# A change to a kernel

A Trainium2 kernel in raw Bass. Each change is traced through the code before it is run; then its result is given, and at the end why.

## The inputs

From the reference program:

~~~python
kernel_name = 'mk_adj_preln_d1_adj_r2_6c22e1'
~~~

The reference program's inputs, by name, type and shape:

~~~text
x: float32 [4096, 128]
adj: float32 [4096, 4096]
L0_gnn_v_node_feats: float32 [4096, 128]
L0_gnn_uv_W1: float32 [128, 128]
L0_gnn_uv_b1: float32 [128]
L0_gnn_uv_W2: float32 [128, 128]
L0_gnn_uv_b2: float32 [128]
L0_gnn_uv_W3: float32 [128, 128]
L0_gnn_uv_b3: float32 [128]
L0_gnn_vu_W1: float32 [128, 128]
L0_gnn_vu_b1: float32 [128]
L0_gnn_vu_W2: float32 [128, 128]
L0_gnn_vu_b2: float32 [128]
L0_gnn_vu_W3: float32 [128, 128]
L0_gnn_vu_b3: float32 [128]
~~~

## The kernel

This version passes the check below.

~~~python
import concourse.bass as bass
from concourse import mybir
from contextlib import ExitStack
F32 = mybir.dt.float32
F32R = mybir.dt.float32r
ALU = mybir.AluOpType
ACT = mybir.ActivationFunctionType
P = 128
KT = 4
B = KT * P
RAW = 4
SPLIT = 5
LAG = 2
AHEAD = 2
TUNE = (1.3, 3.0, 5.0, 0.5)
SLOPE = 0.01
EPS = 1e-5
LAST = 5
def sweep_blocks(NB):
    def first_sweep(i):
        upper = [(i, j, 1, None) for j in range(i + 1, NB)]
        lower = [(i, j, 1, 2) for j in range(i)]
        row = []
        while upper or lower:
            if upper:
                row.append(upper.pop(0))
            if lower and (len(lower) > 1 or not upper):
                row.append(lower.pop(0))
        return row + [(i, i, 1, 2)]
    blocks = [(i, j, 1, None) for j in range(2, NB) for i in (0, 1)]
    blocks += [(0, 1, 1, None), (1, 1, 1, 2), (0, 0, 1, 2), (1, 0, 1, 2)]
    for i in range(2, NB):
        blocks += first_sweep(i)
    for p in (2, 4):
        up = [(i, j, p, p + 1) for i in range(NB - 2, -1, -1) for j in range(NB - 1, i, -1)]
        down = [(i, j, p + 1, p + 2 if p + 2 <= LAST else None) for i in range(NB) for j in range(i + 1)]
        up.insert(0, up.pop(2))
        down.insert(0, down.pop(2))
        blocks += up + down
    return blocks
def plan(blocks, NB):
    PRODUCT, LAYER, TO_LAYER1, TO_NEXT, TO_Y = 2.6, 0.9, TUNE[0], TUNE[1], TUNE[2]
    LOAD, SPLIT_TIME, EARLY = 2.92, 2.6, TUNE[3]
    need, rows, seen = {}, {}, {}
    for t, (i, j, p, q) in enumerate(blocks):
        for kind, r in (("lead", p), ("trail", q)):
            if r:
                need[(r, i)] = need.get((r, i), 0) + 1
                rows[(kind, r, i)] = rows.get((kind, r, i), 0) + 1
    known = {(0, j): 4.0 + 4.0 * ((j - 2) % NB) for j in range(NB)}
    order, jobs, waiting, splits = [], [], [], {}
    slot, ready, loaded = {}, {}, []
    groups, open_groups = {}, {"lead": [], "trail": []}
    bank_free = {"lead": [(0, None), (1, None)], "trail": [(0, None), (1, None)]}
    todo = {("lead", t) for t in range(len(blocks))} | {("trail", t) for t in range(len(blocks)) if blocks[t][3]}
    done = set()
    layer_done = [0, 0, 0]
    now = 0.0
    arriving = []
    def take_slot(k, at):
        t = len(slot)
        if t == len(blocks):
            return
        start = max(loaded[-1] if loaded else 2.0, ready[t - RAW] + 2.0 if t >= RAW else 0.0)
        loaded.append(start + LOAD)
        ready[t] = max(loaded[-1], at, ready[t - 1] if t else 0.0) + SPLIT_TIME
        slot[t] = k
        arriving.append((max(at, loaded[t]), t))
    def put_splits():
        while arriving and (arriving[0][0] <= now + EARLY or ready[arriving[0][1]] <= now + 0.1):
            splits.setdefault(len(order) - 1, []).append(arriving.pop(0)[1])
    def key_of(kind, t):
        i, _, p, q = blocks[t]
        return (kind, p if kind == "lead" else q, i)
    def when(kind, t):
        key = key_of(kind, t)
        y = (key[1] - 1, blocks[t][1])
        if t not in slot or ready[t] > now or y not in known or (kind == "trail" and ("lead", t) not in done):
            return None
        if key not in groups and not bank_free[kind]:
            return None
        if need[key[1:]] == 1 and len(jobs) > layer_done[0]:
            return None
        return max(known[y], ready[t])
    def product(kind, t):
        nonlocal now
        key = key_of(kind, t)
        if key not in groups:
            groups[key] = bank_free[kind].pop(0)
        put_splits()
        todo.discard((kind, t))
        done.add((kind, t))
        order.append((kind, t))
        now += PRODUCT
        rows[key] -= 1
        need[key[1:]] -= 1
        if rows[key] == 0:
            bank_free[kind].append((groups[key][0], key))
            if need[key[1:]] == 0:
                jobs.append((key[1], key[2], kind, t))
                waiting.append([now + TO_LAYER1, 1, len(jobs) - 1])
        if kind == "trail" or not blocks[t][3]:
            take_slot(slot[t], now)
    for k in range(SPLIT):
        take_slot(k, 0.0)
    while todo or waiting:
        able = [w for w in waiting if w[1] == 3 or layer_done[w[1]] >= w[2]]
        able = [w for w in able if layer_done[w[1] - 1] == w[2]]
        due = [w for w in able if w[0] <= now]
        if due:
            w = min(due, key=lambda w: w[2])
            waiting.remove(w)
            put_splits()
            now += LAYER
            order.append((f"layer{w[1]}", w[2]))
            layer_done[w[1] - 1] += 1
            if w[1] < 3:
                waiting.append([now + TO_NEXT, w[1] + 1, w[2]])
            else:
                known[jobs[w[2]][:2]] = now + TO_Y
            continue
        leads = [("lead", t) for t in range(len(blocks)) if ("lead", t) in todo and t in slot]
        trails = [("trail", t) for t in range(len(blocks)) if ("trail", t) in todo and ("lead", t) in done]
        times = {e: when(*e) for e in leads + trails}
        go_lead = [e for e in leads if times[e] is not None and times[e] <= now]
        go_trail = [e for e in trails if times[e] is not None and times[e] <= now]
        if go_trail and (not go_lead or len(trails) > LAG):
            product(*go_trail[0])
        elif go_lead:
            product(*go_lead[0])
        else:
            later = [t for t in list(times.values()) + [w[0] for w in able] if t is not None]
            now = max(now + 0.05, min([t for t in later if t > now] + [now + 0.2]))
    plan.time = now
    return order, jobs, splits, slot, groups
def build(nc, x, adj_blocks, weights, biases, out):
    NB = adj_blocks.shape[0]
    N = NB * B
    blocks = sweep_blocks(NB)
    order, jobs, splits, slot, groups = plan(blocks, NB)
    job_of = {(p, i): m for m, (p, i, _, _) in enumerate(jobs)}
    product_no, last_use = {}, {}
    for kind, a in order:
        if kind in ("lead", "trail"):
            product_no[(kind, a)] = len(product_no) + 1
            last_use[a] = product_no[(kind, a)]
    before_in_slot, holder = {}, {}
    for t in range(len(blocks)):
        before_in_slot[t] = holder.get(slot[t])
        holder[slot[t]] = t
    def row_of(kind, t):
        return (kind, blocks[t][2 if kind == "lead" else 3], blocks[t][0])
    first, last = {}, {}
    for e in product_no:
        first.setdefault(row_of(*e), e)
        last[row_of(*e)] = e
    job_end = {(kind, t): m for m, (_, _, kind, t) in enumerate(jobs)}
    saves = [e for e in product_no if last[row_of(*e)] == e and e not in job_end]
    assert all(kind == "trail" for kind, _ in saves)
    save_no = {e: n + 1 for n, e in enumerate(saves)}
    saved_as = {row_of(*e)[1:]: n for e, n in save_no.items()}
    with ExitStack() as ctx:
        def sbuf(name, shape, dt=F32):
            return ctx.enter_context(nc.sbuf_tensor(name, shape, dt))
        def psum(name):
            return ctx.enter_context(nc.psum_tensor(name, [P, B], F32))
        def sem(name):
            return ctx.enter_context(nc.semaphore(name))
        raw = [sbuf(f"raw{k}", [P, KT * B]) for k in range(RAW)]
        a_hi = [sbuf(f"a_hi{k}", [P, KT * B], F32R) for k in range(SPLIT)]
        a_lo = [sbuf(f"a_lo{k}", [P, KT * B], F32R) for k in range(SPLIT)]
        y_hi = [sbuf(f"y_hi{g}", [P, N], F32R) for g in range(2)]
        y_lo = [sbuf(f"y_lo{g}", [P, N], F32R) for g in range(2)]
        partial = [sbuf(f"partial{i}", [P, B]) for i in range(NB)]
        x0 = sbuf("x0", [P, B])
        h1 = sbuf("h1", [P, B])
        h2 = sbuf("h2", [P, B])
        yv = sbuf("yv", [P, B])
        w_sb = [[sbuf(f"w{s}{n}", [P, P]) for n in range(3)] for s in range(2)]
        b_sb = [[sbuf(f"b{s}{n}", [P, 1]) for n in range(2)] for s in range(2)]
        b3_sb = [sbuf(f"b3_{s}", [P, P]) for s in range(2)]
        stats = sbuf("stats", [P, KT, 6])
        moments = sbuf("moments", [P, NB * KT, 2])
        std = sbuf("std", [P, NB * KT])
        rstd = sbuf("rstd", [P, NB * KT])
        shift = sbuf("shift", [P, NB * KT])
        bank = {"lead": [psum(f"lead{k}") for k in range(2)],
                "trail": [psum(f"trail{k}") for k in range(2)]}
        ps1, ps2, ps3 = psum("ps1"), psum("ps2"), psum("ps3")
        weights_landed = sem("weights_landed")
        x_landed = [sem(f"x_landed{j}") for j in range(NB)]
        raw_landed = [sem(f"raw_landed{k}") for k in range(RAW)]
        hi_ready = sem("hi_ready")
        lo_ready = sem("lo_ready")
        products = sem("products")
        saved = sem("saved")
        x0_ready = sem("x0_ready")
        layer_done = [sem(f"layer{n + 1}_done") for n in range(3)]
        bias1_done = sem("bias1_done")
        bias2_done = sem("bias2_done")
        h1_ready = sem("h1_ready")
        h2_ready = sem("h2_ready")
        bias3_done = sem("bias3_done")
        relu3_done = sem("relu3_done")
        y_hi_ready = sem("y_hi_ready")
        y_ready = sem("y_ready")
        norm_step = sem("norm_step")
        var_ready = sem("var_ready")
        std_ready = sem("std_ready")
        rstd_ready = sem("rstd_ready")
        scaled = sem("scaled")
        relu_ready = sem("relu_ready")
        y0_hi_ready = sem("y0_hi_ready")
        h_ready = sem("h_ready")
        x_again = [sem(f"x_again{i}") for i in range(NB)]
        out_written = sem("out_written")
        block = ctx.enter_context(nc.Block())
        h_order = []
        for _, j, _, _ in blocks:
            if j not in h_order:
                h_order.append(j)
        assert [b[1] for b in blocks[0:2 * NB:2]] == h_order
        def x_rows(i):
            return x[i * B:(i + 1) * B, :].rearrange("(k p) f -> p k f", p=P)
        def tiles(buf):
            return buf[:, :].rearrange("p (k f) -> p k f", f=P)
        def final(m):
            return jobs[m][0] == LAST
        def y_at(m):
            p, i = jobs[m][:2]
            return (y_hi[p % 2][:, i * B:(i + 1) * B], y_lo[p % 2][:, i * B:(i + 1) * B])
        def splits_before(m):
            return sum(not final(k) for k in range(m))
        def pieces_now(n, pieces):
            if n + 1 == len(order) or order[n + 1][0] in ("lead", "trail"):
                return len(pieces)
            return AHEAD
        @block.sync
        def _(sp):
            def load_weights():
                for s in range(2):
                    for n in range(3):
                        sp.dma_start(w_sb[s][n][:, :], weights[s][n]).then_inc(weights_landed, 16)
                    for n in range(2):
                        sp.dma_start(b_sb[s][n][:, :], biases[s][n].rearrange("(p a) -> p a", a=1))\
                            .then_inc(weights_landed, 16)
                    sp.dma_start(b3_sb[s][:, :], biases[s][2].partition_broadcast(P))\
                        .then_inc(weights_landed, 16)
            for t, (i, j, _, _) in enumerate(blocks):
                if t < NB:
                    sp.dma_start(tiles(partial[h_order[t]]), x_rows(h_order[t])).then_inc(x_landed[h_order[t]], 16)
                if t >= RAW:
                    sp.wait_ge(lo_ready, KT * (t - RAW + 1))
                sp.dma_start(raw[t % RAW][:, :], adj_blocks[i, j, :, :]).then_inc(raw_landed[t % RAW], 16)
                if t == NB:
                    load_weights()
        @block.gpsimd
        def _(pool):
            for n, j in enumerate(h_order):
                pool.wait_ge(rstd_ready, n + 1)
                if n:
                    pool.wait_ge(h_ready, n)
                for k in range(KT):
                    c = n * KT + k
                    ins = pool.tensor_scalar(yv[:, k * P:(k + 1) * P], partial[j][:, k * P:(k + 1) * P],
                                             rstd[:, c:c + 1], shift[:, c:c + 1], ALU.mult, ALU.add)
                ins.then_inc(scaled, 1)
                pool.wait_ge(scaled, n + 1)
                pool.tensor_scalar(yv[:, :], yv[:, :], 0.0, None, ALU.max).then_inc(relu_ready, 1)
                pool.wait_ge(y0_hi_ready, n + 1)
                at = slice(j * B, (j + 1) * B)
                pool.tensor_tensor(y_lo[0][:, at], yv[:, :], y_hi[0][:, at].bitcast(F32), ALU.subtract)\
                    .then_inc(h_ready, 1)
            ends = [m for m in range(len(jobs)) if final(m)]
            def store(m):
                i = jobs[m][1]
                pool.wait_ge(y_ready, m + 1)
                pool.dma_start(out[i * B:(i + 1) * B, :].rearrange("(k p) f -> p k f", p=P),
                               tiles(partial[i])).then_inc(out_written, 16)
            for n, m in enumerate(ends):
                i = jobs[m][1]
                pool.wait_ge(x0_ready, m + 1)
                pool.dma_start(tiles(partial[i]), x_rows(i)).then_inc(x_again[i], 16)
                if n:
                    store(ends[n - 1])
            store(ends[-1])
            pool.wait_ge(out_written, 16 * len(ends))
        @block.scalar
        def _(act):
            def root(n):
                act.wait_ge(var_ready, n + 1)
                at = slice(n * KT, (n + 1) * KT)
                act.activation(std[:, at], std[:, at], ACT.Sqrt).then_inc(std_ready, 1)
            def y0_hi(n):
                j = h_order[n]
                act.wait_ge(relu_ready, n + 1)
                act.activation(y_hi[0][:, j * B:(j + 1) * B], yv[:, :], ACT.Copy).then_inc(y0_hi_ready, 1)
            def split_hi(t, k):
                if t == 0 and k == 0:
                    root(0)
                    root(1)
                    y0_hi(0)
                if k == 0:
                    if before_in_slot[t] is not None:
                        act.wait_ge(products, last_use[before_in_slot[t]])
                    act.wait_ge(raw_landed[t % RAW], 16 * (t // RAW + 1))
                at = slice(k * B, (k + 1) * B)
                act.activation(a_hi[slot[t]][:, at], raw[t % RAW][:, at], ACT.Copy).then_inc(hi_ready, 1)
                n = t // 2
                if t % 2 == 0 and k == 3 and n + 2 < NB:
                    root(n + 2)
                if t % 2 == 1 and k == 1 and n + 1 < NB:
                    y0_hi(n + 1)
            for t in splits[-1]:
                for k in range(KT):
                    split_hi(t, k)
            tail = []
            for n, (kind, a) in enumerate(order):
                m, s = a, 1 - jobs[a][0] % 2 if kind[:5] == "layer" else None
                if kind == "layer1":
                    if m == 0:
                        act.wait_ge(weights_landed, 16 * 12)
                    act.wait_ge(layer_done[0], m + 1)
                    if m >= 1:
                        act.wait_ge(layer_done[1], m)
                    act.activation(h1[:, :], ps1[:, :], ACT.Identity, bias=b_sb[s][0][:, 0:1]).then_inc(bias1_done, 1)
                elif kind == "layer2":
                    act.wait_ge(layer_done[1], m + 1)
                    if m >= 1:
                        act.wait_ge(layer_done[2], m)
                    act.activation(h2[:, :], ps2[:, :], ACT.Identity, bias=b_sb[s][1][:, 0:1]).then_inc(bias2_done, 1)
                elif kind == "layer3" and not final(m):
                    act.wait_ge(relu3_done, m + 1)
                    act.activation(y_at(m)[0], yv[:, :], ACT.Copy).then_inc(y_hi_ready, 1)
                tail += [(t, k) for t in splits.get(n, []) for k in range(KT)]
                now = pieces_now(n, tail)
                for piece in tail[:now]:
                    split_hi(*piece)
                tail = tail[now:]
        @block.vector
        def _(dve):
            step = [0]
            def own(ins):
                step[0] += 1
                ins.then_inc(norm_step, 1)
                dve.wait_ge(norm_step, step[0])
            def leaky_relu(h):
                return dve.scalar_tensor_tensor(out=h[:, :], in0=h[:, :], scalar=SLOPE, in1=h[:, :],
                                                op0=ALU.mult, op1=ALU.max)
            def variance(n):
                j = h_order[n]
                dve.wait_ge(x_landed[j], 16)
                for k in range(KT):
                    ins = dve.bn_stats(stats[:, k, :], partial[j][:, k * P:(k + 1) * P])
                own(ins)
                for k in range(KT):
                    ins = dve.bn_aggr(moments[:, n * KT + k, :], stats[:, k, :])
                own(ins)
                at = slice(n * KT, (n + 1) * KT)
                dve.tensor_scalar(std[:, at], moments[:, at, 1], EPS, None, ALU.add).then_inc(var_ready, 1)
            def scale(n):
                at = slice(n * KT, (n + 1) * KT)
                dve.wait_ge(std_ready, n + 1)
                own(dve.reciprocal(rstd[:, at], std[:, at]))
                dve.scalar_tensor_tensor(out=shift[:, at], in0=moments[:, at, 0], scalar=-1.0,
                                         in1=rstd[:, at], op0=ALU.mult, op1=ALU.mult).then_inc(rstd_ready, 1)
            def split_lo(t, k):
                if t == 0 and k == 0:
                    for n in range(2):
                        variance(n)
                        scale(n)
                dve.wait_ge(hi_ready, KT * t + k + 1)
                at = slice(k * B, (k + 1) * B)
                dve.tensor_tensor(a_lo[slot[t]][:, at], raw[t % RAW][:, at],
                                  a_hi[slot[t]][:, at].bitcast(F32), ALU.subtract).then_inc(lo_ready, 1)
                n = t // 2
                if t % 2 == 0 and k == 1 and n + 2 < NB:
                    variance(n + 2)
                if t % 2 == 1 and k == 1 and n + 2 < NB:
                    scale(n + 2)
            for t in splits[-1]:
                for k in range(KT):
                    split_lo(t, k)
            tail = []
            for n, (kind, a) in enumerate(order):
                if kind in ("lead", "trail"):
                    t, e = a, (kind, a)
                    src = bank[kind][groups[row_of(kind, t)][0]]
                    if e in job_end:
                        m = job_end[e]
                        p, i = jobs[m][:2]
                        dve.wait_ge(products, product_no[e])
                        if m >= 1:
                            dve.wait_ge(layer_done[0], m)
                        if (p, i) in saved_as:
                            dve.wait_ge(saved, saved_as[(p, i)])
                            ins = dve.tensor_tensor(x0[:, :], src[:, :], partial[i][:, :], ALU.add)
                        else:
                            ins = dve.tensor_copy(x0[:, :], src[:, :])
                        ins.then_inc(x0_ready, 1)
                    elif e in save_no:
                        i = blocks[t][0]
                        dve.wait_ge(products, product_no[e])
                        dve.tensor_copy(partial[i][:, :], src[:, :]).then_inc(saved, 1)
                elif kind in ("layer1", "layer2"):
                    m = a
                    h, biased, ready = (h1, bias1_done, h1_ready) if kind == "layer1" else (h2, bias2_done, h2_ready)
                    dve.wait_ge(biased, m + 1)
                    leaky_relu(h).then_inc(ready, 1)
                elif kind == "layer3":
                    m = a
                    p, i = jobs[m][:2]
                    if m == 0:
                        dve.wait_ge(weights_landed, 16 * 12)
                    dve.wait_ge(layer_done[2], m + 1)
                    if m >= 1:
                        dve.wait_ge(y_ready, m)
                    dve.tensor_tensor(tiles(yv), tiles(ps3),
                                      b3_sb[1 - p % 2][:, :].unsqueeze(1).to_broadcast([P, KT, P]),
                                      ALU.add).then_inc(bias3_done, 1)
                    dve.wait_ge(bias3_done, m + 1)
                    leaky_relu(yv).then_inc(relu3_done, 1)
                    if final(m):
                        dve.wait_ge(relu3_done, m + 1)
                        dve.wait_ge(x_again[i], 16)
                        dve.tensor_tensor(partial[i][:, :], partial[i][:, :], yv[:, :], ALU.add)\
                            .then_inc(y_ready, 1)
                    else:
                        hi, lo = y_at(m)
                        dve.wait_ge(y_hi_ready, splits_before(m) + 1)
                        dve.tensor_tensor(lo, yv[:, :], hi.bitcast(F32), ALU.subtract).then_inc(y_ready, 1)
                tail += [(t, k) for t in splits.get(n, []) for k in range(KT)]
                now = pieces_now(n, tail)
                for piece in tail[:now]:
                    split_lo(*piece)
                tail = tail[now:]
        @block.tensor
        def _(pe):
            for kind, a in order:
                if kind in ("lead", "trail"):
                    t, e = a, (kind, a)
                    i, j, p, q = blocks[t]
                    r = p if kind == "lead" else q
                    row = row_of(kind, t)
                    dst = bank[kind][groups[row][0]][:, :]
                    if r == 1:
                        pe.wait_ge(h_ready, h_order.index(j) + 1)
                    else:
                        pe.wait_ge(y_ready, job_of[(r - 1, j)] + 1)
                    if first[row] == e and groups[row][1]:
                        before = last[groups[row][1]]
                        if before in job_end:
                            pe.wait_ge(x0_ready, job_end[before] + 1)
                        else:
                            pe.wait_ge(saved, save_no[before])
                    for k in range(KT):
                        yk = slice((j * KT + k) * P, (j * KT + k + 1) * P)
                        ak = slice(k * B, (k + 1) * B)
                        yh, yl = y_hi[(r - 1) % 2][:, yk], y_lo[(r - 1) % 2][:, yk]
                        ah, al = a_hi[slot[t]][:, ak], a_lo[slot[t]][:, ak]
                        if kind == "lead":
                            pe.wait_ge(lo_ready, KT * t + k + 1)
                        pe.matmul(dst, yh, ah, start=(first[row] == e and k == 0), stop=False)
                        pe.matmul(dst, yh, al, start=False, stop=False)
                        ins = pe.matmul(dst, yl, ah, start=False, stop=(last[row] == e and k == KT - 1))
                    ins.then_inc(products, 1)
                    continue
                m, s = a, 1 - jobs[a][0] % 2
                w = w_sb[s][int(kind[-1]) - 1][:, :]
                if kind == "layer1":
                    if m == 0:
                        pe.wait_ge(weights_landed, 16 * 12)
                    pe.wait_ge(x0_ready, m + 1)
                    if m >= 1:
                        pe.wait_ge(h1_ready, m)
                    pe.matmul(ps1[:, :], w, x0[:, :], start=True, stop=True).then_inc(layer_done[0], 1)
                elif kind == "layer2":
                    pe.wait_ge(h1_ready, m + 1)
                    if m >= 1:
                        pe.wait_ge(h2_ready, m)
                    pe.matmul(ps2[:, :], w, h1[:, :], start=True, stop=True).then_inc(layer_done[1], 1)
                else:
                    pe.wait_ge(h2_ready, m + 1)
                    if m >= 1:
                        pe.wait_ge(bias3_done, m)
                    for k in range(KT):
                        ins = pe.matmul(ps3[:, k * P:(k + 1) * P], h2[:, k * P:(k + 1) * P], w,
                                        start=True, stop=True)
                    ins.then_inc(layer_done[2], 1)
def kernel(x, adj, L0_gnn_v_node_feats, L0_gnn_uv_W1, L0_gnn_uv_b1, L0_gnn_uv_W2, L0_gnn_uv_b2,
           L0_gnn_uv_W3, L0_gnn_uv_b3, L0_gnn_vu_W1, L0_gnn_vu_b1, L0_gnn_vu_W2, L0_gnn_vu_b2,
           L0_gnn_vu_W3, L0_gnn_vu_b3):
    import numpy as np
    import concourse.bacc as bacc
    from concourse.bass_utils import run_bass_kernel_spmd
    x = np.asarray(x)
    nb = x.shape[0] // B
    blocks = np.ascontiguousarray(np.asarray(adj).reshape(nb, B, nb, KT, P).transpose(0, 2, 4, 3, 1)
                                  .reshape(nb, nb, P, KT * B))
    arrays = {"x": x, "adj_blocks": blocks}
    for side, ws in (("uv", (L0_gnn_uv_W1, L0_gnn_uv_W2, L0_gnn_uv_W3)),
                     ("vu", (L0_gnn_vu_W1, L0_gnn_vu_W2, L0_gnn_vu_W3))):
        for n, w in enumerate(ws):
            arrays[f"{side}_w{n + 1}"] = np.asarray(w)
    for side, bs in (("uv", (L0_gnn_uv_b1, L0_gnn_uv_b2, L0_gnn_uv_b3)),
                     ("vu", (L0_gnn_vu_b1, L0_gnn_vu_b2, L0_gnn_vu_b3))):
        for n, b in enumerate(bs):
            arrays[f"{side}_b{n + 1}"] = np.asarray(b)
    nc = bacc.Bacc("TRN2", target_bir_lowering=False, num_devices=1)
    ap = {name: nc.dram_tensor(name, a.shape, mybir.dt.from_np(a.dtype), kind="ExternalInput").ap()
          for name, a in arrays.items()}
    out = nc.dram_tensor("out", x.shape, mybir.dt.from_np(x.dtype), kind="ExternalOutput").ap()
    build(nc, ap["x"], ap["adj_blocks"],
          [[ap[f"{side}_w{n + 1}"] for n in range(3)] for side in ("uv", "vu")],
          [[ap[f"{side}_b{n + 1}"] for n in range(3)] for side in ("uv", "vu")], out)
    return run_bass_kernel_spmd(nc, [arrays], core_ids=[0]).results[0]["out"]
~~~

## The check

Each version is built for the chip and then run in the instruction-level simulator with its race detector on. The run must end, and the outputs must be finite and agree with the reference within bounds. A version can fail by a data race, a semaphore race, a deadlock, NaN or inf, wrong values, a read of memory that it has not written, or a refusal by the build. The simulator fills memory that was never written with NaN and refuses most reads of bytes that still belong to an earlier tile.

## Change 1, to the kernel above

~~~diff
--- before.py
+++ after.py
@@ -10,7 +10,11 @@
 B = KT * P
 RAW = 4
 SPLIT = 5
-LAG = 2
+UP = [(2, 0), (5, 1), (5, 2)]
+DOWN = [(2, 0), (5, 0)]
+LAG = 3
+PARTS = 2
+W = B // PARTS
 AHEAD = 2
 TUNE = (1.3, 3.0, 5.0, 0.5)
 SLOPE = 0.01
@@ -34,8 +38,10 @@
     for p in (2, 4):
         up = [(i, j, p, p + 1) for i in range(NB - 2, -1, -1) for j in range(NB - 1, i, -1)]
         down = [(i, j, p + 1, p + 2 if p + 2 <= LAST else None) for i in range(NB) for j in range(i + 1)]
-        up.insert(0, up.pop(2))
-        down.insert(0, down.pop(2))
+        for a, b in UP:
+            up.insert(b, up.pop(a))
+        for a, b in DOWN:
+            down.insert(b, down.pop(a))
         blocks += up + down
     return blocks
 def plan(blocks, NB):
@@ -222,10 +228,17 @@
         assert [b[1] for b in blocks[0:2 * NB:2]] == h_order
         def x_rows(i):
             return x[i * B:(i + 1) * B, :].rearrange("(k p) f -> p k f", p=P)
-        def tiles(buf):
-            return buf[:, :].rearrange("p (k f) -> p k f", f=P)
+        def tiles(buf, at=slice(0, B)):
+            return buf[:, at].rearrange("p (k f) -> p k f", f=P)
+        parts = [(n + 1, slice(n * W, (n + 1) * W)) for n in range(PARTS)]
         def final(m):
             return jobs[m][0] == LAST
+        ends = [m for m in range(len(jobs)) if final(m)]
+        def store(queue, m):
+            i = jobs[m][1]
+            queue.wait_ge(y_ready, PARTS * (m + 1))
+            queue.dma_start(out[i * B:(i + 1) * B, :].rearrange("(k p) f -> p k f", p=P),
+                            tiles(partial[i])).then_inc(out_written, 16)
         def y_at(m):
             p, i = jobs[m][:2]
             return (y_hi[p % 2][:, i * B:(i + 1) * B], y_lo[p % 2][:, i * B:(i + 1) * B])
@@ -254,37 +267,31 @@
                 sp.dma_start(raw[t % RAW][:, :], adj_blocks[i, j, :, :]).then_inc(raw_landed[t % RAW], 16)
                 if t == NB:
                     load_weights()
+            store(sp, ends[-1])
+            sp.wait_ge(out_written, 16 * len(ends))
         @block.gpsimd
         def _(pool):
-            for n, j in enumerate(h_order):
+            for n, j in enumerate(h_order[1:], 1):
                 pool.wait_ge(rstd_ready, n + 1)
-                if n:
-                    pool.wait_ge(h_ready, n)
+                pool.wait_ge(h_ready, n)
                 for k in range(KT):
                     c = n * KT + k
                     ins = pool.tensor_scalar(yv[:, k * P:(k + 1) * P], partial[j][:, k * P:(k + 1) * P],
                                              rstd[:, c:c + 1], shift[:, c:c + 1], ALU.mult, ALU.add)
                 ins.then_inc(scaled, 1)
-                pool.wait_ge(scaled, n + 1)
+                pool.wait_ge(scaled, n)
                 pool.tensor_scalar(yv[:, :], yv[:, :], 0.0, None, ALU.max).then_inc(relu_ready, 1)
                 pool.wait_ge(y0_hi_ready, n + 1)
                 at = slice(j * B, (j + 1) * B)
                 pool.tensor_tensor(y_lo[0][:, at], yv[:, :], y_hi[0][:, at].bitcast(F32), ALU.subtract)\
                     .then_inc(h_ready, 1)
-            ends = [m for m in range(len(jobs)) if final(m)]
-            def store(m):
-                i = jobs[m][1]
-                pool.wait_ge(y_ready, m + 1)
-                pool.dma_start(out[i * B:(i + 1) * B, :].rearrange("(k p) f -> p k f", p=P),
-                               tiles(partial[i])).then_inc(out_written, 16)
             for n, m in enumerate(ends):
                 i = jobs[m][1]
-                pool.wait_ge(x0_ready, m + 1)
+                pool.wait_ge(x0_ready, PARTS * (m + 1))
                 pool.dma_start(tiles(partial[i]), x_rows(i)).then_inc(x_again[i], 16)
                 if n:
-                    store(ends[n - 1])
-            store(ends[-1])
-            pool.wait_ge(out_written, 16 * len(ends))
+                    store(pool, ends[n - 1])
+            pool.wait_ge(out_written, 16 * (len(ends) - 1))
         @block.scalar
         def _(act):
             def root(n):
@@ -294,11 +301,10 @@
             def y0_hi(n):
                 j = h_order[n]
                 act.wait_ge(relu_ready, n + 1)
-                act.activation(y_hi[0][:, j * B:(j + 1) * B], yv[:, :], ACT.Copy).then_inc(y0_hi_ready, 1)
+                act.activation(y_hi[0][:, j * B:(j + 1) * B], yv[:, :], ACT.Relu).then_inc(y0_hi_ready, 1)
             def split_hi(t, k):
                 if t == 0 and k == 0:
                     root(0)
-                    root(1)
                     y0_hi(0)
                 if k == 0:
                     if before_in_slot[t] is not None:
@@ -307,7 +313,11 @@
                 at = slice(k * B, (k + 1) * B)
                 act.activation(a_hi[slot[t]][:, at], raw[t % RAW][:, at], ACT.Copy).then_inc(hi_ready, 1)
                 n = t // 2
-                if t % 2 == 0 and k == 3 and n + 2 < NB:
+                if (t, k) == (0, 2):
+                    root(1)
+                if (t, k) == (1, 3):
+                    root(2)
+                if t % 2 == 0 and t and k == 3 and n + 2 < NB:
                     root(n + 2)
                 if t % 2 == 1 and k == 1 and n + 1 < NB:
                     y0_hi(n + 1)
@@ -320,18 +330,23 @@
                 if kind == "layer1":
                     if m == 0:
                         act.wait_ge(weights_landed, 16 * 12)
-                    act.wait_ge(layer_done[0], m + 1)
                     if m >= 1:
-                        act.wait_ge(layer_done[1], m)
-                    act.activation(h1[:, :], ps1[:, :], ACT.Identity, bias=b_sb[s][0][:, 0:1]).then_inc(bias1_done, 1)
+                        act.wait_ge(layer_done[1], PARTS * m)
+                    for n1, at in parts:
+                        act.wait_ge(layer_done[0], PARTS * m + n1)
+                        act.activation(h1[:, at], ps1[:, at], ACT.Identity, bias=b_sb[s][0][:, 0:1])\
+                            .then_inc(bias1_done, 1)
                 elif kind == "layer2":
-                    act.wait_ge(layer_done[1], m + 1)
                     if m >= 1:
-                        act.wait_ge(layer_done[2], m)
-                    act.activation(h2[:, :], ps2[:, :], ACT.Identity, bias=b_sb[s][1][:, 0:1]).then_inc(bias2_done, 1)
+                        act.wait_ge(layer_done[2], PARTS * m)
+                    for n1, at in parts:
+                        act.wait_ge(layer_done[1], PARTS * m + n1)
+                        act.activation(h2[:, at], ps2[:, at], ACT.Identity, bias=b_sb[s][1][:, 0:1])\
+                            .then_inc(bias2_done, 1)
                 elif kind == "layer3" and not final(m):
-                    act.wait_ge(relu3_done, m + 1)
-                    act.activation(y_at(m)[0], yv[:, :], ACT.Copy).then_inc(y_hi_ready, 1)
+                    for n1, at in parts:
+                        act.wait_ge(relu3_done, PARTS * m + n1)
+                        act.activation(y_at(m)[0][:, at], yv[:, at], ACT.Copy).then_inc(y_hi_ready, 1)
                 tail += [(t, k) for t in splits.get(n, []) for k in range(KT)]
                 now = pieces_now(n, tail)
                 for piece in tail[:now]:
@@ -344,8 +359,8 @@
                 step[0] += 1
                 ins.then_inc(norm_step, 1)
                 dve.wait_ge(norm_step, step[0])
-            def leaky_relu(h):
-                return dve.scalar_tensor_tensor(out=h[:, :], in0=h[:, :], scalar=SLOPE, in1=h[:, :],
+            def leaky_relu(h, at):
+                return dve.scalar_tensor_tensor(out=h[:, at], in0=h[:, at], scalar=SLOPE, in1=h[:, at],
                                                 op0=ALU.mult, op1=ALU.max)
             def variance(n):
                 j = h_order[n]
@@ -364,19 +379,40 @@
                 own(dve.reciprocal(rstd[:, at], std[:, at]))
                 dve.scalar_tensor_tensor(out=shift[:, at], in0=moments[:, at, 0], scalar=-1.0,
                                          in1=rstd[:, at], op0=ALU.mult, op1=ALU.mult).then_inc(rstd_ready, 1)
+            def first_y0():
+                j = h_order[0]
+                dve.wait_ge(rstd_ready, 1)
+                for k in range(KT):
+                    at = slice(k * P, (k + 1) * P)
+                    ins = dve.tensor_scalar(yv[:, at], partial[j][:, at], rstd[:, k:k + 1], shift[:, k:k + 1],
+                                            ALU.mult, ALU.add)
+                ins.then_inc(relu_ready, 1)
+                dve.wait_ge(y0_hi_ready, 1)
+                at = slice(j * B, (j + 1) * B)
+                dve.scalar_tensor_tensor(out=y_lo[0][:, at], in0=yv[:, :], scalar=0.0,
+                                         in1=y_hi[0][:, at].bitcast(F32), op0=ALU.max, op1=ALU.subtract)\
+                    .then_inc(h_ready, 1)
             def split_lo(t, k):
                 if t == 0 and k == 0:
-                    for n in range(2):
-                        variance(n)
-                        scale(n)
+                    variance(0)
+                    scale(0)
+                    first_y0()
                 dve.wait_ge(hi_ready, KT * t + k + 1)
                 at = slice(k * B, (k + 1) * B)
                 dve.tensor_tensor(a_lo[slot[t]][:, at], raw[t % RAW][:, at],
                                   a_hi[slot[t]][:, at].bitcast(F32), ALU.subtract).then_inc(lo_ready, 1)
                 n = t // 2
-                if t % 2 == 0 and k == 1 and n + 2 < NB:
+                if (t, k) == (0, 0):
+                    variance(1)
+                if (t, k) == (0, 3):
+                    scale(1)
+                if (t, k) == (1, 1):
+                    variance(2)
+                if (t, k) == (2, 0):
+                    scale(2)
+                if t % 2 == 0 and t and k == 1 and n + 2 < NB:
                     variance(n + 2)
-                if t % 2 == 1 and k == 1 and n + 2 < NB:
+                if t % 2 == 1 and t > 1 and k == 1 and n + 2 < NB:
                     scale(n + 2)
             for t in splits[-1]:
                 for k in range(KT):
@@ -391,44 +427,53 @@
                         p, i = jobs[m][:2]
                         dve.wait_ge(products, product_no[e])
                         if m >= 1:
-                            dve.wait_ge(layer_done[0], m)
+                            dve.wait_ge(layer_done[0], PARTS * m)
                         if (p, i) in saved_as:
                             dve.wait_ge(saved, saved_as[(p, i)])
-                            ins = dve.tensor_tensor(x0[:, :], src[:, :], partial[i][:, :], ALU.add)
-                        else:
-                            ins = dve.tensor_copy(x0[:, :], src[:, :])
-                        ins.then_inc(x0_ready, 1)
+                        for _, at in parts:
+                            if (p, i) in saved_as:
+                                ins = dve.tensor_tensor(x0[:, at], src[:, at], partial[i][:, at], ALU.add)
+                            else:
+                                ins = dve.tensor_copy(x0[:, at], src[:, at])
+                            ins.then_inc(x0_ready, 1)
                     elif e in save_no:
                         i = blocks[t][0]
                         dve.wait_ge(products, product_no[e])
                         dve.tensor_copy(partial[i][:, :], src[:, :]).then_inc(saved, 1)
                 elif kind in ("layer1", "layer2"):
                     m = a
-                    h, biased, ready = (h1, bias1_done, h1_ready) if kind == "layer1" else (h2, bias2_done, h2_ready)
-                    dve.wait_ge(biased, m + 1)
-                    leaky_relu(h).then_inc(ready, 1)
+                    h, biased, ready = ((h1, bias1_done, h1_ready) if kind == "layer1"
+                                        else (h2, bias2_done, h2_ready))
+                    for n1, at in parts:
+                        dve.wait_ge(biased, PARTS * m + n1)
+                        leaky_relu(h, at).then_inc(ready, 1)
                 elif kind == "layer3":
                     m = a
                     p, i = jobs[m][:2]
                     if m == 0:
                         dve.wait_ge(weights_landed, 16 * 12)
-                    dve.wait_ge(layer_done[2], m + 1)
                     if m >= 1:
-                        dve.wait_ge(y_ready, m)
-                    dve.tensor_tensor(tiles(yv), tiles(ps3),
-                                      b3_sb[1 - p % 2][:, :].unsqueeze(1).to_broadcast([P, KT, P]),
-                                      ALU.add).then_inc(bias3_done, 1)
-                    dve.wait_ge(bias3_done, m + 1)
-                    leaky_relu(yv).then_inc(relu3_done, 1)
+                        dve.wait_ge(y_ready, PARTS * m)
+                    for n1, at in parts:
+                        dve.wait_ge(layer_done[2], PARTS * m + n1)
+                        dve.tensor_tensor(tiles(yv, at), tiles(ps3, at),
+                                          b3_sb[1 - p % 2][:, :].unsqueeze(1).to_broadcast([P, W // P, P]),
+                                          ALU.add).then_inc(bias3_done, 1)
+                    for n1, at in parts:
+                        dve.wait_ge(bias3_done, PARTS * m + n1)
+                        leaky_relu(yv, at).then_inc(relu3_done, 1)
                     if final(m):
-                        dve.wait_ge(relu3_done, m + 1)
                         dve.wait_ge(x_again[i], 16)
-                        dve.tensor_tensor(partial[i][:, :], partial[i][:, :], yv[:, :], ALU.add)\
-                            .then_inc(y_ready, 1)
+                        for n1, at in parts:
+                            dve.wait_ge(relu3_done, PARTS * m + n1)
+                            dve.tensor_tensor(partial[i][:, at], partial[i][:, at], yv[:, at], ALU.add)\
+                                .then_inc(y_ready, 1)
                     else:
                         hi, lo = y_at(m)
-                        dve.wait_ge(y_hi_ready, splits_before(m) + 1)
-                        dve.tensor_tensor(lo, yv[:, :], hi.bitcast(F32), ALU.subtract).then_inc(y_ready, 1)
+                        for n1, at in parts:
+                            dve.wait_ge(y_hi_ready, PARTS * splits_before(m) + n1)
+                            dve.tensor_tensor(lo[:, at], yv[:, at], hi[:, at].bitcast(F32), ALU.subtract)\
+                                .then_inc(y_ready, 1)
                 tail += [(t, k) for t in splits.get(n, []) for k in range(KT)]
                 now = pieces_now(n, tail)
                 for piece in tail[:now]:
@@ -445,12 +490,10 @@
                     dst = bank[kind][groups[row][0]][:, :]
                     if r == 1:
                         pe.wait_ge(h_ready, h_order.index(j) + 1)
-                    else:
-                        pe.wait_ge(y_ready, job_of[(r - 1, j)] + 1)
                     if first[row] == e and groups[row][1]:
                         before = last[groups[row][1]]
                         if before in job_end:
-                            pe.wait_ge(x0_ready, job_end[before] + 1)
+                            pe.wait_ge(x0_ready, PARTS * (job_end[before] + 1))
                         else:
                             pe.wait_ge(saved, save_no[before])
                     for k in range(KT):
@@ -458,6 +501,8 @@
                         ak = slice(k * B, (k + 1) * B)
                         yh, yl = y_hi[(r - 1) % 2][:, yk], y_lo[(r - 1) % 2][:, yk]
                         ah, al = a_hi[slot[t]][:, ak], a_lo[slot[t]][:, ak]
+                        if r > 1 and k % (W // P) == 0:
+                            pe.wait_ge(y_ready, PARTS * job_of[(r - 1, j)] + k // (W // P) + 1)
                         if kind == "lead":
                             pe.wait_ge(lo_ready, KT * t + k + 1)
                         pe.matmul(dst, yh, ah, start=(first[row] == e and k == 0), stop=False)
@@ -470,23 +515,25 @@
                 if kind == "layer1":
                     if m == 0:
                         pe.wait_ge(weights_landed, 16 * 12)
-                    pe.wait_ge(x0_ready, m + 1)
                     if m >= 1:
-                        pe.wait_ge(h1_ready, m)
-                    pe.matmul(ps1[:, :], w, x0[:, :], start=True, stop=True).then_inc(layer_done[0], 1)
+                        pe.wait_ge(h1_ready, PARTS * m)
+                    for n1, at in parts:
+                        pe.wait_ge(x0_ready, PARTS * m + n1)
+                        pe.matmul(ps1[:, at], w, x0[:, at], start=True, stop=True).then_inc(layer_done[0], 1)
                 elif kind == "layer2":
-                    pe.wait_ge(h1_ready, m + 1)
                     if m >= 1:
-                        pe.wait_ge(h2_ready, m)
-                    pe.matmul(ps2[:, :], w, h1[:, :], start=True, stop=True).then_inc(layer_done[1], 1)
+                        pe.wait_ge(h2_ready, PARTS * m)
+                    for n1, at in parts:
+                        pe.wait_ge(h1_ready, PARTS * m + n1)
+                        pe.matmul(ps2[:, at], w, h1[:, at], start=True, stop=True).then_inc(layer_done[1], 1)
                 else:
-                    pe.wait_ge(h2_ready, m + 1)
                     if m >= 1:
-                        pe.wait_ge(bias3_done, m)
-                    for k in range(KT):
-                        ins = pe.matmul(ps3[:, k * P:(k + 1) * P], h2[:, k * P:(k + 1) * P], w,
-                                        start=True, stop=True)
-                    ins.then_inc(layer_done[2], 1)
+                        pe.wait_ge(bias3_done, PARTS * m)
+                    for n1, at in parts:
+                        pe.wait_ge(h2_ready, PARTS * m + n1)
+                        for k in range(at.start, at.stop, P):
+                            ins = pe.matmul(ps3[:, k:k + P], h2[:, k:k + P], w, start=True, stop=True)
+                        ins.then_inc(layer_done[2], 1)
 def kernel(x, adj, L0_gnn_v_node_feats, L0_gnn_uv_W1, L0_gnn_uv_b1, L0_gnn_uv_W2, L0_gnn_uv_b2,
            L0_gnn_uv_W3, L0_gnn_uv_b3, L0_gnn_vu_W1, L0_gnn_vu_b1, L0_gnn_vu_W2, L0_gnn_vu_b2,
            L0_gnn_vu_W3, L0_gnn_vu_b3):
~~~

### Trace

1. The diff, in order:
- Constants: `UP`, `DOWN`, `LAG = 3`, `PARTS = 2`, `W = 256`. The order of `blocks` in the later sweeps changes.
- `tiles` takes a column range. `parts` is `(1, 0:256)`, `(2, 256:512)`. `store` takes a queue and waits `PARTS * (m + 1)` on `y_ready`.
- SP: issues the last store and waits `out_written`. Pool: starts at `n = 1`, keeps the other stores, and ends on `16 * (len(ends) - 1)`.
- ACT: `y0_hi` uses Relu; roots move. Layers 1 to 3 run in halves on `ps1`, `ps2`, `h1`, `h2`, `yv`.
- DVE: `first_y0` writes `yv` and `y_lo[0]`; variance and scale move. `x0`, leaky relu, the ps3 bias and the y split run in halves.
- PE: `y_ready` waits move inside the k loop; layers issue one matmul per half, layer 3 two.

2. Block order. The first six of `up` become rows NB-3 (nearest), NB-4 (two blocks), NB-2, NB-3, NB-4. Could two lead banks and five slots jam? The first two rows take both banks, but the fifth block closes row NB-3 and returns its bank, so NB-2 can open. In `down`, (2,2) and (1,1) open both banks and (1,0), in the fourth place, closes row 1; then (0,0) opens. Trails of the closed rows then return slots. `plan` admits only ready work, and ACT, DVE and PE all walk the one emitted `order`. No jam shows.

3. First y0. DVE runs `variance(0)`, `scale(0)`, then waits `rstd_ready` 1, so both `rstd` and `shift` are complete. Four `tensor_scalar` calls fill `yv`, and the last raises `relu_ready` to 1. ACT writes `relu(yv)` to `y_hi[0]` and raises `y0_hi_ready`; DVE computes `max(yv, 0) - hi` and raises `h_ready` to 1. Pool at n = 1 waits `rstd_ready` 2 and `h_ready` 1 before it touches `yv`. Its `scaled` wait is 1, matching one increment. The values equal the earlier ones.

4. Can the moved roots lock ACT and DVE? ACT does hi(0,0), (0,1), (0,2), then `root(1)`, which needs `var_ready` 2. DVE gives it after lo(0,0), needing only hi(0,0). `scale(1)` follows lo(0,3) and needs that root. `root(2)` after hi(1,3) needs `variance(2)` after lo(1,1); hi(1,1) came earlier. `scale(2)` after lo(2,0) finds it done. `y0_hi(1)` at (1,1) needs Pool, whose `rstd_ready` 2 comes from `scale(1)`. At t = 2, root 3 matches variance 3, and t = 3 scales it. Every n below NB is covered once; no cycle.

5. Half counts. For m = 0, `x0_ready` goes 1, 2; PE waits 1, 2. For m = 5, `PARTS * m + n1` gives 11 and 12. x0 is rewritten only at `layer_done[0] >= 2m`; ps1 only at `h1_ready >= 2m`; h1 only at `layer_done[1] >= 2m`. The product waits at k = 0 and k = 2 read `2 * job + 1` and `+ 2`: half 0 holds y columns for k = 0, 1, half 1 for k = 2, 3. `y_hi_ready` counts `2 * splits_before(m)`. All agree, by address.

6. The same halves by PSUM bank. PE runs:
`pe.wait_ge(x0_ready, PARTS * m + n1)`
`pe.matmul(ps1[:, at], w, x0[:, at], start=True, stop=True).then_inc(layer_done[0], 1)`
ACT runs `act.wait_ge(layer_done[0], PARTS * m + n1)` and then the activation reading `ps1[:, at]`. `ps1` is [128, 512] fp32, 2 KiB per partition, so both halves lie in one bank. With m = 0, `layer_done[0]` = 1 lets ACT read columns 0:256. Does anything hold PE's second matmul until that read ends? PE's only wait is `x0_ready` 2, which DVE raises from its second copy, without any wait on ACT. `h1_ready` is waited only before the loop, with the previous job's count. Nothing orders PE's write of 256:512 and ACT's read of 0:256. The Trainium skill's PSUM page states that two different engines in one bank and quadrant at once collide even on disjoint columns, with an error and wrong reads. Before the change ACT waited for the one full-bank matmul and PE's next write waited `h1_ready`.

7. Layer 2 has the same pattern: ACT reads ps2 half 0 at `layer_done[1]` = 2m + 1, while PE's second matmul needs only `h1_ready` 2m + 2. In layer 3 DVE reads `tiles(ps3, at)` at `layer_done[2]` = 2m + 1, while PE may still write columns 256:512 of ps3 once `h2_ready` = 2m + 2. Clearing of written-bits by `start=True` does not hurt data, since each matmul is a group of its own; the exposure is simultaneous access.

8. Lead and trail banks: DVE reads both halves of `src` itself, and PE reopens the bank only at `x0_ready` of `PARTS * (job + 1)` or at `saved`. This place is guarded.

9. Stores. `out_written` is now raised by Pool's stores and by SP's last store. Pool's final wait is `16 * (len(ends) - 1)`. Could SP's 16 stand in for one of Pool's? SP waits only `y_ready` of the last job, not Pool's last store, so with one Pool store still in flight the count can reach that value through SP's increment. The wait can be met by different increments. SP's own wait, for the whole total, needs all of them, so output is complete; the ambiguity remains, and it arises at the kernel's end.

10. `partial[i]` reuse: DVE's last half of x0 precedes `x0_ready` 2(m + 1), after which Pool reloads x; DVE adds after `x_again`. Ordered. Operands: halves of fp32 buffers, a `to_broadcast` of [P, 2, P], and Relu on ACT are of kinds already used. No new large buffer appears.

11. Weighing: the unordered bank sharing in ps1 stands at the first layer job and repeats each job in ps1, ps2 and ps3. The ambiguous `out_written` wait stands only at the end. Arithmetic, schedule and capacity look sound. The forecast is a PSUM bank conflict, met at layer 1 of the first job; the semaphore ambiguity is second. The doubt is whether the detector treats disjoint columns of one bank as a conflict.

Verdict before the run: it fails with a data race (chance of passing: 27 in 100).

### Result

The version failed with a data race.

~~~text
PsumBankConflict: PSUM bank conflict (core 0): Activation READ(ps1) and the earlier PE WRITE(ps1) both use PSUM bank 4, partitions 0-31, and nothing orders them: the earlier instruction is PE instruction #182 and engine Activation is only synchronized with PE instructions through #181.
Prior Instruction I-5291 :  PE Matmult wait:S[x0_ready]>=2 out=[dt.float32@ps1_set+256:[[512, 128], [1, 256]]] in=[dt.float32@x0_set+256:[[512, 128], [1, 256]], dt.float32@w00_set:[[128, 128], [1, 128]]] start_tensor_calc=True stop_tensor_calc=True tile_size=(128, 128) tile_position=(0, 0)  update:S[layer1_done]++1
Current Instruction I-689 : ACT Activation wait:S[layer1_done]>=1 out=[dt.float32@h1_set:[[512, 128], [1, 256]]] in=[dt.float32@ps1_set:[[512, 128], [1, 256]], dt.float32@b00_set:[[1, 128], [1, 1]], 1, 0] func=ActivationFunctionType.Identity  update:S[bias1_done]++1
~~~

## Trying a fix

Step 6 found it: PE #182 is the `x0_ready` 2 matmul into ps1 columns 256:512, while Activation's `layer1_done` 1 wait covers only #181. Step 7's ps2 and ps3 reads need the same full-bank wait. Step 9's Pool wait must count every `out_written` increment.

~~~diff
--- before.py
+++ after.py
@@ -292,5 +292,5 @@
                 if n:
                     store(pool, ends[n - 1])
-            pool.wait_ge(out_written, 16 * (len(ends) - 1))
+            pool.wait_ge(out_written, 16 * len(ends))
         @block.scalar
         def _(act):
@@ -334,5 +334,5 @@
                         act.wait_ge(layer_done[1], PARTS * m)
                     for n1, at in parts:
-                        act.wait_ge(layer_done[0], PARTS * m + n1)
+                        act.wait_ge(layer_done[0], PARTS * (m + 1))
                         act.activation(h1[:, at], ps1[:, at], ACT.Identity, bias=b_sb[s][0][:, 0:1])\
                             .then_inc(bias1_done, 1)
@@ -341,5 +341,5 @@
                         act.wait_ge(layer_done[2], PARTS * m)
                     for n1, at in parts:
-                        act.wait_ge(layer_done[1], PARTS * m + n1)
+                        act.wait_ge(layer_done[1], PARTS * (m + 1))
                         act.activation(h2[:, at], ps2[:, at], ACT.Identity, bias=b_sb[s][1][:, 0:1])\
                             .then_inc(bias2_done, 1)
@@ -456,5 +456,5 @@
                         dve.wait_ge(y_ready, PARTS * m)
                     for n1, at in parts:
-                        dve.wait_ge(layer_done[2], PARTS * m + n1)
+                        dve.wait_ge(layer_done[2], PARTS * (m + 1))
                         dve.tensor_tensor(tiles(yv, at), tiles(ps3, at),
                                           b3_sb[1 - p % 2][:, :].unsqueeze(1).to_broadcast([P, W // P, P]),
~~~

Each reader now starts after both PE halves, and the existing `h1_ready`, `h2_ready` and `bias3_done` waits guard the next job's writes. PE's second half never needs a read of the bank it fills, so no cycle appears. Pool's final count includes SP's store, which SP issues without waiting on Pool. The remaining risk is a fault hidden behind the first, in the reordered blocks or the early normalisation; their counts agree on recounting. Chance of passing: 88 in 100.

The patched version stopped with an error in the simulator.

~~~text
RuntimeError: Attempt to update semaphore #145 out_written but it's being used by a software dma
~~~

### A second try, on top of the first

The run no longer reports the PSUM conflict; it stops on a fault of the change that the first one hid and that the first patch's Pool wait did not cure. The message says that `out_written` is in use by a software DMA when something else updates it. `store(pool, ends[n - 1])` issues its DMA from Pool, the software path, and `store(sp, ends[-1])` issues one from SP, the hardware path; both end in `.then_inc(out_written, 16)`. The change set this off by moving the last store to SP. The last store should stay there, so it needs a semaphore of its own. Then SP waits for 16 on it and Pool for its own `len(ends) - 1` stores on `out_written`. The other printed DMA semaphores each have one issuing engine.

~~~diff
--- before.py
+++ after.py
@@ -221,4 +221,5 @@
         x_again = [sem(f"x_again{i}") for i in range(NB)]
         out_written = sem("out_written")
+        last_written = sem("last_written")
         block = ctx.enter_context(nc.Block())
         h_order = []
@@ -235,9 +236,9 @@
             return jobs[m][0] == LAST
         ends = [m for m in range(len(jobs)) if final(m)]
-        def store(queue, m):
+        def store(queue, m, written):
             i = jobs[m][1]
             queue.wait_ge(y_ready, PARTS * (m + 1))
             queue.dma_start(out[i * B:(i + 1) * B, :].rearrange("(k p) f -> p k f", p=P),
-                            tiles(partial[i])).then_inc(out_written, 16)
+                            tiles(partial[i])).then_inc(written, 16)
         def y_at(m):
             p, i = jobs[m][:2]
@@ -268,6 +269,6 @@
                 if t == NB:
                     load_weights()
-            store(sp, ends[-1])
-            sp.wait_ge(out_written, 16 * len(ends))
+            store(sp, ends[-1], last_written)
+            sp.wait_ge(last_written, 16)
         @block.gpsimd
         def _(pool):
@@ -291,6 +292,6 @@
                 pool.dma_start(tiles(partial[i]), x_rows(i)).then_inc(x_again[i], 16)
                 if n:
-                    store(pool, ends[n - 1])
-            pool.wait_ge(out_written, 16 * len(ends))
+                    store(pool, ends[n - 1], out_written)
+            pool.wait_ge(out_written, 16 * (len(ends) - 1))
         @block.scalar
         def _(act):
~~~

Every DMA semaphore now belongs to one issuing engine, and each final wait counts exactly the stores that raise its semaphore, so neither is ambiguous. Together the two waits cover all output blocks. The full-bank waits of the first try stay. One more semaphore is a small demand. The simulator had reached a store's semaphore before it stopped, which suggests that the layers run through; wrong values or a late race could still show. Chance of passing: 92 in 100.

The patched version passed the check.

The pass shows that the detector finds no bank conflict in the patched version and that `last_written` removed the second error; it was not run on a chip. The patch cures both faults. It gives up the overlap of the first half's bias read with the second half's matmul. The first try's "without waiting on Pool" holds only directly: the last `y_ready` needs Pool's `x_again` load.

## Why change 1 failed

The deciding rule, in the message and on the PSUM page of the Trainium skill, is that bank and quadrant count, not columns. In the passing kernel one matmul filled the bank before `act.wait_ge(layer_done[0], m + 1)`, and PE's next write waited for `h1_ready`.

The second fault follows another rule, which the second message shows for the simulator: it refuses an update by a DMA issued from another engine, here SP's hardware DMA, of a semaphore that a DMA issued from Pool is using. Before the change Pool issued every store, so `out_written` had one kind of user.

A chip would be exposed to the first fault too: the page reports `PSUM_COLLISION` and mostly wrong reads for such overlaps, disjoint columns included. This kernel on a chip was not run.

The trace in hindsight. Step 6 decided it. Step 10 is false in "Relu on ACT are of kinds already used": ACT in the earlier kernel used `Copy`, `Identity` and `Sqrt`, and `ACT.Relu` is new, though harmless here. The first result settles step 11's doubt: the detector does object to disjoint columns of one bank. The ps2 and ps3 pairs of step 7 follow the same pattern, but the message does not name them; the patched version mends them in the same way, and no run tested them alone.

Step 9 looked at the right semaphore and saw an ambiguous count, but not that Pool's and SP's DMAs may not share it. Counting all the stores left that error standing. The patched version separates the semaphores, which removes the ambiguity as well; the ambiguous wait was never reported by a run.

To carry over. When a full-bank PSUM result is cut into column halves with a semaphore count each, check that the reader of the first half is ordered against the matmul writing the second half, because the halves still share a bank. When a DMA moves to another issuing engine, check who else raises its semaphore.
